# Sync-queue waits around the residual reload of `x1` in stage A

A Trainium2 kernel in raw Bass, reviewed for correctness before it was run.

## The reference

~~~python
import numpy as np
import jax
import jax.numpy as jnp
def _softmax(x, axis=-1):
    return jax.nn.softmax(x, axis=axis)
def _gelu(x):
    return jax.nn.gelu(x, approximate=True)
def _silu(x):
    return jax.nn.silu(x)
def _sigmoid(x):
    return jax.nn.sigmoid(x)
def _layernorm(x, axis=-1, eps=1e-05):
    m = jnp.mean(x, axis=axis, keepdims=True)
    v = jnp.var(x, axis=axis, keepdims=True)
    return (x - m) / jnp.sqrt(v + eps)
def _scatter_add(tgt, idx, src, axis=0):
    return tgt.at[idx].add(src)
def _segment_sum(src, seg, n):
    return jax.ops.segment_sum(src, seg, n)
kernel_name = 'mk_flamingo_gated_d1_seqx_r4_6e78ff'
def setup_inputs(seed: int=0):
    np.random.seed(seed)
    _w = jnp.asarray
    def _rec_inputs():
        import jax
        import jax.numpy as jnp
        _rk = jax.random.key(seed)
        x = 7.22e-05 + 1 * jax.random.normal(jax.random.fold_in(_rk, 1), (16, 256, 512), jnp.float32)
        _lenS = 256 - jax.random.randint(jax.random.fold_in(_rk, 7), (16,), 0, max(1, 256 // 4) + 1, jnp.int32)
        _lenS2 = 256 - jax.random.randint(jax.random.fold_in(_rk, 8), (16,), 0, max(1, 256 // 4) + 1, jnp.int32)
        _ctx_512P = jax.random.normal(jax.random.fold_in(_rk, 11), (16, 16, 128), jnp.float32)
        _ctx_512c = jax.random.dirichlet(jax.random.fold_in(_rk, 511), 0.3 * jnp.ones((16,), jnp.float32), (16, 256))
        _ctx_512t = jnp.einsum('bsk,bkd->bsd', _ctx_512c, _ctx_512P)
        _ctx_512t = _ctx_512t * jax.lax.rsqrt(jnp.mean(jnp.square(_ctx_512t)) + 1e-12) * 0.953939
        ctx_512 = -0.000514642 + 1.00011 * (_ctx_512t + 0.3 * jax.random.normal(jax.random.fold_in(_rk, 611), (16, 256, 128), jnp.float32))
        _g = jax.random.normal(jax.random.fold_in(_rk, 9001), (2, 1), jnp.float32)
        _g = jnp.sign(_g) * jnp.maximum(jnp.abs(_g), 1.0) + (_g == 0) * 1.0
        g_xattn = _g[0]
        g_ffn = _g[1]
        return (x, ctx_512, g_xattn, g_ffn)
    x, ctx_512, g_xattn, g_ffn = _rec_inputs()
    def _L0_xattn_setup():
        import jax, jax.numpy as jnp
        import numpy as np
        B, S, H, NH, L = (2, 512, 512, 16, 128)
        HD = H // NH
        key = jax.random.key(seed)
        k1, k2, k3, k4, k5 = jax.random.split(key, 5)
        scale = 0.02
        return {'q': jax.random.normal(k1, (B, S, H), dtype=jnp.float32), 'latent_kv': jax.random.normal(k2, (B, S, L), dtype=jnp.float32), 'Wq': jax.random.normal(k3, (H, H), dtype=jnp.float32) * scale, 'Wkv_expand': jax.random.normal(k4, (2 * H, L), dtype=jnp.float32) * scale, 'Wout': jax.random.normal(k5, (H, H), dtype=jnp.float32) * scale}
    _L0_xattn_all = _L0_xattn_setup()
    _L0_xattn_in = {k: v for k, v in _L0_xattn_all.items() if k in ('Wq', 'Wkv_expand', 'Wout')}
    del _L0_xattn_all
    def _L0_ffn_setup():
        import jax, jax.numpy as jnp
        import numpy as np
        QMAX = 127.0
        EPS = 1e-08
        def _quant_dequant(v, axis):
            scale = jnp.max(jnp.abs(v), axis=axis, keepdims=True) / QMAX
            scale = jnp.maximum(scale, EPS)
            q = jnp.clip(jnp.round(v / scale), -QMAX, QMAX)
            return q * scale
        def _ste(v, axis):
            return v + jax.lax.stop_gradient(_quant_dequant(v, axis) - v)
        key = jax.random.key(seed)
        k1, k2, k3 = jax.random.split(key, 3)
        H, I = (512, 1408)
        x = jax.random.normal(k1, (4, 512, H), dtype=jnp.float32)
        w_gate_up = jax.random.normal(k2, (2 * I, H), dtype=jnp.float32) * H ** (-0.5)
        w_down = jax.random.normal(k3, (H, I), dtype=jnp.float32) * I ** (-0.5)
        return {'x': x, 'w_gate_up': w_gate_up, 'w_down': w_down}
    _L0_ffn_all = _L0_ffn_setup()
    _L0_ffn_in = {k: v for k, v in _L0_ffn_all.items() if k in ('w_gate_up', 'w_down')}
    del _L0_ffn_all
    return {'x': x, 'ctx_512': ctx_512, 'g_xattn': g_xattn, 'g_ffn': g_ffn, 'L0_xattn_Wq': _L0_xattn_in['Wq'], 'L0_xattn_Wkv_expand': _L0_xattn_in['Wkv_expand'], 'L0_xattn_Wout': _L0_xattn_in['Wout'], 'L0_ffn_w_gate_up': _L0_ffn_in['w_gate_up'], 'L0_ffn_w_down': _L0_ffn_in['w_down']}
def reference(x, ctx_512, g_xattn, g_ffn, L0_xattn_Wq, L0_xattn_Wkv_expand, L0_xattn_Wout, L0_ffn_w_gate_up, L0_ffn_w_down):
    import jax
    import jax.numpy as jnp
    def _L0_xattn_ref(q, latent_kv, Wq, Wkv_expand, Wout):
        import jax, jax.numpy as jnp
        import numpy as np
        B, S, H, NH, L = (2, 512, 512, 16, 128)
        HD = H // NH
        b, sq, _ = q.shape
        sk = latent_kv.shape[1]
        qp = q @ Wq.T
        kv = latent_kv @ Wkv_expand.T
        k, v = jnp.split(kv, 2, axis=-1)
        qh = qp.reshape(b, sq, NH, HD).transpose(0, 2, 1, 3)
        kh = k.reshape(b, sk, NH, HD).transpose(0, 2, 1, 3)
        vh = v.reshape(b, sk, NH, HD).transpose(0, 2, 1, 3)
        inv_sqrt_d = 1.0 / jnp.sqrt(jnp.float32(HD))
        scores = jnp.einsum('bhqd,bhkd->bhqk', qh, kh) * inv_sqrt_d
        causal = jnp.tril(jnp.ones((sq, sk), dtype=bool))
        scores = jnp.where(causal, scores, jnp.finfo(scores.dtype).min)
        attn = jax.nn.softmax(scores, axis=-1)
        out = jnp.einsum('bhqk,bhkd->bhqd', attn, vh)
        out = out.transpose(0, 2, 1, 3).reshape(b, sq, H)
        return out @ Wout.T
    def _L0_ffn_ref(x, w_gate_up, w_down):
        import jax, jax.numpy as jnp
        import numpy as np
        QMAX = 127.0
        EPS = 1e-08
        def _quant_dequant(v, axis):
            scale = jnp.max(jnp.abs(v), axis=axis, keepdims=True) / QMAX
            scale = jnp.maximum(scale, EPS)
            q = jnp.clip(jnp.round(v / scale), -QMAX, QMAX)
            return q * scale
        def _ste(v, axis):
            return v + jax.lax.stop_gradient(_quant_dequant(v, axis) - v)
        I = w_down.shape[1]
        xq = _ste(x, axis=-1)
        w1q = _ste(w_gate_up, axis=-1)
        gate_up = jnp.einsum('bsh,oh->bso', xq, w1q)
        gate, up = (gate_up[..., :I], gate_up[..., I:])
        h = jax.nn.silu(gate) * up
        hq = _ste(h, axis=-1)
        w2q = _ste(w_down, axis=-1)
        return jnp.einsum('bsi,oi->bso', hq, w2q)
    x = x + jnp.tanh(g_xattn[0]) * _L0_xattn_ref(_layernorm(x, axis=-1), ctx_512, L0_xattn_Wq, L0_xattn_Wkv_expand, L0_xattn_Wout)
    x = x + jnp.tanh(g_ffn[0]) * _L0_ffn_ref(_layernorm(x, axis=-1), L0_ffn_w_gate_up, L0_ffn_w_down)
    return x
_drawn_inputs = setup_inputs
def setup_inputs(seed=0):
    import zlib
    import numpy as np
    out = dict(_drawn_inputs(seed))
    spreads = {}
    factors = {'L0_xattn_Wq': 17.048}
    for name, (base, spread) in spreads.items():
        noise = np.random.default_rng([zlib.crc32(name.encode()), seed]).standard_normal(out[name].shape)
        drawn = base * np.exp(spread * noise) if base else spread * noise
        out[name] = jnp.asarray(drawn.astype(out[name].dtype))
    for name, factor in factors.items():
        out[name] = (out[name] * factor).astype(out[name].dtype)
    return out
~~~

## The kernel before

This version passed the check below.

Parts that the change does not touch are left out, as marked.

~~~python
from contextlib import ExitStack
import concourse.bass as bass
from concourse import mybir
F32 = mybir.dt.float32
F32R = mybir.dt.float32r
BF16 = mybir.dt.bfloat16
ALU = mybir.AluOpType
ACT = mybir.ActivationFunctionType
AX = mybir.AxisListType
P = 128
HD = 32
BLOCKS = 4
DMA = 16
ROUND = 12582912.0
QMAX = 127.0
QEPS = 1e-8
LNEPS = 1e-5
MASKED = -1e37
LOWEST = -3e38
def wait_for(eng, sem, count):
    if isinstance(count, int) and count <= 0:
        return
    eng.wait_ge(sem, count)
def stand_alone(eng, passed):
    eng.sem_inc(passed, 1)
def gated_block(nc, x, ctxT, g_xattn, g_ffn, WqT, WkvT, WoT, w1, w2, out):
    B, S, H = x.shape
    L = ctxT.shape[0]
    I = w2.shape[1]
    ST = S // P
    KH = H // P
    NHEAD = H // HD
    GROUPS = NHEAD // BLOCKS
    PAIRS = NHEAD // 2
    CAUSAL = S + P
    NT = B * ST
    W1T = 2 * I // P
    IT = I // P
    SCALE = float(HD) ** -0.5
    assert L == P and ST == 2 and KH == 4 and GROUPS == 4 and 2 * H <= 1024
    CHUNKS = [(0, 512), (512, 512), (1024, I - 1024)]
    HALVES = [(0, 6), (6, IT - 6)]
    MOVES = 3 * BLOCKS
    x1_scratch = nc.dram_tensor("x1_scratch", (NT, P, H), F32, kind="Internal").ap()
    xq_scratch = nc.dram_tensor("xq_scratch", (NT, P, H), BF16, kind="Internal").ap()
    w1_scratch = nc.dram_tensor("w1_scratch", (P, KH, 2 * I), BF16, kind="Internal").ap()
    w2_scratch = nc.dram_tensor("w2_scratch", (P, IT, H), BF16, kind="Internal").ap()
    with ExitStack() as top:
        def place(stack):
            return lambda name, shape, dt: stack.enter_context(nc.sbuf_tensor(name, shape, dt))
        def sem(name):
            return top.enter_context(nc.semaphore(name))
        keep = place(top)
        psum = top.enter_context(nc.psum_tensor("psum", [P, 8, 512], F32))
        def bank16(k):
            return psum[:, k, :].bitcast(BF16)
        passed = {n: sem(n + "_passed") for n in ("sp", "pool", "dve")}
        ident = keep("ident", [P, P], F32)
        ident16 = keep("ident16", [P, P], BF16)
        ones = keep("ones", [P, P], F32)
        round_bias = keep("round_bias", [P, 1], F32)
        w_scale = keep("w_scale", [P, W1T + KH], F32)
        x_scale = keep("x_scale", [P, NT, 2], F32)
        gates = keep("gates", [P, 2], F32)
        stage_a = ExitStack()
        inA = place(stage_a)
        wq_hi = inA("wq_hi", [P, KH, H], F32R)
        wq_lo = inA("wq_lo", [P, KH, H], F32R)
        wo_hi = inA("wo_hi", [P, KH, H], F32R)
        wo_lo = inA("wo_lo", [P, KH, H], F32R)
        wkv_hi = inA("wkv_hi", [P, 2 * H], F32R)
        wkv_lo = inA("wkv_lo", [P, 2 * H], F32R)
        mask = inA("mask", [P, S], F32)
        spread = inA("spread", [P, GROUPS, P], F32R)
        one_in_4 = inA("one_in_4", [P, GROUPS, HD], F32)
        lo_rows = inA("lo_rows", [P, 1], F32)
        neg_half = inA("neg_half", [P, 1], F32)
        lo_tab = inA("lo_tab", [P, GROUPS * BLOCKS], F32)
        graw = inA("graw", [P, 2], F32)
        xln = inA("xln", [P, ST, H], F32)
        xT_hi = inA("xT_hi", [P, KH, S], F32R)
        xT_lo = inA("xT_lo", [P, KH, S], F32R)
        both = inA("both", [P, KH, S], F32)
        craw = inA("craw", [P, S], F32)
        c_hi = inA("c_hi", [P, S], F32R)
        c_lo = inA("c_lo", [P, S], F32R)
        q_hi = inA("q_hi", [P, KH, S], F32R)
        q_lo = inA("q_lo", [P, KH, S], F32R)
        k_hi = inA("k_hi", [P, KH, S], F32R)
        k_lo = inA("k_lo", [P, KH, S], F32R)
        qs = inA("qs", [P, 2, NHEAD, S], F32R)
        ks = inA("ks", [P, 2, NHEAD, S], F32R)
        v = inA("v", [P, 2, ST, H], F32)
        junk = inA("junk", [P, 2, S], F32)
        mx = inA("mx", [P, 2, ST, NHEAD], F32)
        nm = inA("nm", [P, ST, 2, NHEAD], F32R)
        nmT = inA("nmT", [2 * NHEAD, S], F32R)
        prob = inA("prob", [P, 2, 2, CAUSAL // P, 2, P], F32)
        u = inA("u", [P, GROUPS, S], F32)
        o_hi = inA("o_hi", [P, GROUPS, S], F32R)
        o_lo = inA("o_lo", [P, GROUPS, S], F32R)
        rec = inA("rec", [P, S], F32)
        rec_hi = inA("rec_hi", [P, S], F32R)
        rec2 = inA("rec2", [P, S], F32R)
        x1 = inA("x1", [P, ST, H], F32)
        xn2 = inA("xn2", [P, ST, H], F32)
        xq = inA("xq", [P, ST, H], BF16)
        xqT = inA("xqT", [P, ST, KH, P], BF16)
        wrow = inA("wrow", [P, I], F32)
        wint = inA("wint", [P, I], BF16)
        wintT = inA("wintT", [P, IT, P], BF16)
        wmax = inA("wmax", [P, 2], F32)
        wstep = inA("wstep", [P, 2], F32)
        winv = inA("winv", [P, 2], F32)
        st1 = inA("st1", [P, ST, 6], F32)
        mv1 = inA("mv1", [P, ST, 2], F32)
        ve1 = inA("ve1", [P, ST], F32)
        rs1 = inA("rs1", [P, ST], F32)
        nb1 = inA("nb1", [P, ST], F32)
        st2 = inA("st2", [P, ST, 6], F32)
        mv2 = inA("mv2", [P, ST, 2], F32)
        ve2 = inA("ve2", [P, ST], F32)
        rs2 = inA("rs2", [P, ST], F32)
        nb2 = inA("nb2", [P, ST], F32)
        am2 = inA("am2", [P, ST], F32)
        sx2 = inA("sx2", [P, ST], F32)
        ri2 = inA("ri2", [P, ST], F32)
        wq_raw = v[:].rearrange("p a t h -> p (a t) h")
        flat = prob[:].rearrange("p a b k h q -> p (a b k h q)")
        wo_raw = flat[:, 0:KH * H].rearrange("p (k h) -> p k h", k=KH)
        wkv_raw = flat[:, KH * H:(KH + 2) * H]
        spread_f = u[:].rearrange("p g c -> p (g c)")[:, 0:GROUPS * P]
        names = """wq_in wkv_in wo_in g_in const sel table split high gate w_loaded w_max w_step w_inv w_kept w_mag
            w_int w_done w_copied w_stored x_loaded c_loaded xres_loaded q_moved k_moved m_moved x1_stored xq_stored
            ones_set t_done q_done k_done v_done s_done mt_done st_done pv_done bc_done o_done xt_done
            t_hi o_hi q_hi k_hi mt_copied v_copied exp_done u_copied xn2_done xh_done
            t_lo t_copied k_copied max_done nm_hi nm_lo on_done o_lo q_lo k_lo x1_done xt_copied rec_done rec_hi rec_split
            st1 mv1 st2 mv2 am2 sx2 sxk ri2
            c_hi c_split sel_done ve1 rs1 nb1 ve2 rs2 nb2 xm_done xq_done""".split()
        s = {n: sem("a_" + n) for n in names}
        def present(batch):
            return not isinstance(batch, int) or 0 <= batch < B
        PIECES = KH + W1T // 2
        w1_rows = w1.rearrange("(m t p) h -> m p t h", t=2, p=P)
        w1_cols = w1_scratch.rearrange("p k (m t c) -> m p t k c", t=2, c=P)
        def is_piece(i):
            return not isinstance(i, int) or 0 <= i < PIECES
        def of_w2(i):
            return isinstance(i, int) and i < KH
        def halves(i):
            return HALVES if of_w2(i) else [(0, KH), (KH, KH)]
        WORK = [("K", 0, 1), ("K", 1, 1), ("V", 0, 1), ("V", 1, 1), ("BC", 0, -1), ("BC", 1, -1), ("Q", 0, 1),
                ("XT", 0, -2), ("XT", 1, -2), ("O", 0, -1), ("O", 1, -1), ("Q", 1, 1), ("T", 0, 2), ("T", 1, 2),
                ("W", 0, 1), ("W", 1, 1)]
        FREED = {"T": "t_copied", "BC": "on_done", "Q": "q_lo", "K": "k_copied", "O": "x1_done", "V": "v_copied",
                 "XT": "xt_copied", "W": "w_copied"}
        BANK = {w[:2]: 6 + i % 2 for i, w in enumerate(WORK)}
        def work_bank(pe, b, what, t):
            i = [w[:2] for w in WORK].index((what, t))
            at, slot = i, b
            while True:
                at -= 2
                if at < 0:
                    at, slot = at + len(WORK), slot - 1
                    if isinstance(slot, int) and slot < -3:
                        break
                w, k, d = WORK[at]
                if is_piece(slot + d) if w == "W" else present(slot + d):
                    wait_for(pe, s[FREED[w]], 2 * (slot + d) + k + 1)
                    break
            return BANK[what, t]
        LOOP = (3, 11)
        def run_slots(eng, slot):
            for b in range(-3, LOOP[0]):
                slot(b, b % 2, b // 2)
            with eng.Fori(0, (LOOP[1] - LOOP[0]) // 2) as i:
                for d in range(2):
                    slot(2 * i + LOOP[0] + d, (LOOP[0] + d) % 2, i + (LOOP[0] + d) // 2)
            for b in range(LOOP[1], B + 2):
                slot(b, b % 2, b // 2)
        x_tok = x.rearrange("b (t p) h -> b p t h", p=P)
        c_bat = ctxT.rearrange("l (b s) -> b l s", s=S)
        x1_bat = x1_scratch.rearrange("(b t) p h -> b p t h", t=ST)
        xq_bat = xq_scratch.rearrange("(b t) p h -> b p t h", t=ST)
        with nc.Block() as block:
            @block.sync
            def _(sp):
                def spread_heads(hi, lo, dst, order, moved, sem_hi, sem_lo, batch, par):
                    for part in sorted(set(order)):
                        src, ready = ((hi, sem_hi), (lo, sem_lo))[part]
                        sp.wait_ge(ready, 2 * batch + 2)
                        for piece in [k for k in range(3) if order[k] == part]:
                            for j in range(BLOCKS):
                                sp.dma_start(dst[HD * piece:HD * (piece + 1), par, GROUPS * j:GROUPS * (j + 1), :].bitcast(F32),
                                             src[HD * j:HD * (j + 1), :, :].bitcast(F32)).then_inc(moved, DMA)
                def load_piece(i):
                    if of_w2(i):
                        sp.dma_start(wrow[:], w2[i * P:(i + 1) * P, :]).then_inc(s["w_loaded"], DMA)
                    else:
                        sp.dma_start(wrow[:, 0:2 * H].rearrange("p (t h) -> p t h", t=2), w1_rows[i - KH]).then_inc(s["w_loaded"], DMA)
                sp.dma_start(xln[:], x_tok[0]).then_inc(s["x_loaded"], DMA)
                sp.dma_start(wkv_raw, WkvT).then_inc(s["wkv_in"], DMA)
                sp.dma_start(craw[:], c_bat[0]).then_inc(s["c_loaded"], DMA)
                sp.dma_start(wq_raw, WqT.rearrange("(k p) n -> p k n", p=P)).then_inc(s["wq_in"], DMA)
                sp.dma_start(wo_raw, WoT.rearrange("(k p) n -> p k n", p=P)).then_inc(s["wo_in"], DMA)
                sp.dma_start(graw[:, 0:1], g_xattn.rearrange("(a b) -> a b", a=1).broadcast_to((P, 1))).then_inc(s["g_in"], DMA)
                sp.dma_start(graw[:, 1:2], g_ffn.rearrange("(a b) -> a b", a=1).broadcast_to((P, 1))).then_inc(s["g_in"], DMA)
                load_piece(0)
                def slot(b, par, turn):
                    nb, tb = b + 1, b - 1
                    if present(nb):
                        wait_for(sp, s["st_done"], PAIRS * (nb - 1))
                        stand_alone(sp, passed["sp"])
                        spread_heads(k_hi, k_lo, ks, (0, 1, 0), s["k_moved"], s["k_hi"], s["k_lo"], nb, 1 - par)
                    if present(b - 2):
                        sp.wait_ge(s["xt_copied"], 2 * (b - 2) + 2)
                        stand_alone(sp, passed["sp"])
                        sp.dma_start(xq_bat[b - 2], xqT[:].rearrange("p t k c -> p t (k c)")).then_inc(s["xq_stored"], DMA)
                    if present(tb):
                        sp.wait_ge(s["x1_done"], 2 * tb + 2)
                        sp.dma_start(x1_bat[tb], x1[:]).then_inc(s["x1_stored"], DMA)
                    if present(nb):
                        spread_heads(q_hi, q_lo, qs, (0, 0, 1), s["q_moved"], s["q_hi"], s["q_lo"], nb, 1 - par)
                    if present(b + 3) and not (isinstance(b, int) and b == -3):
                        sp.wait_ge(s["c_split"], b + 3)
                        stand_alone(sp, passed["sp"])
                        sp.dma_start(craw[:], c_bat[b + 3]).then_inc(s["c_loaded"], DMA)
                    if present(b):
                        stand_alone(sp, passed["sp"])
                        wait_for(sp, s["xn2_done"], 2 * b)
                        wait_for(sp, s["x1_stored"], DMA * b)
                        stand_alone(sp, passed["sp"])
                        sp.dma_start(x1[:], x_tok[b]).then_inc(s["xres_loaded"], DMA)
                    if is_piece(b + 3) and not (isinstance(b, int) and b == -3):
                        sp.wait_ge(s["w_int"], b + 3)
                        stand_alone(sp, passed["sp"])
                        load_piece(b + 3)
                    if present(b + 3) and not (isinstance(b, int) and b == -3):
                        sp.wait_ge(s["t_done"], 2 * (b + 3))
                        stand_alone(sp, passed["sp"])
                        sp.dma_start(xln[:], x_tok[b + 3]).then_inc(s["x_loaded"], DMA)
                    if is_piece(b + 1):
                        for k, (j0, nj) in enumerate(halves(b + 1)):
                            sp.wait_ge(s["w_copied"], 2 * (b + 1) + k + 1)
                            stand_alone(sp, passed["sp"])
                            if of_w2(b + 1):
                                dst = w2_scratch[:, j0:j0 + nj, (b + 1) * P:(b + 2) * P]
                            else:
                                dst = w1_cols[b + 1 - KH][:, k]
                            sp.dma_start(dst, wintT[:, j0:j0 + nj, :]).then_inc(s["w_stored"], DMA)
                run_slots(sp, slot)
                sp.wait_ge(s["w_stored"], 2 * DMA * PIECES)
                sp.wait_ge(s["x1_stored"], DMA * B)
                sp.wait_ge(s["xq_stored"], DMA * B)
            @block.gpsimd
            def _(pool):
                pool.memset(ident[:], 0.0).then_inc(s["const"], 1)
                pool.memset(mask[:], 0.0).then_inc(s["const"], 1)
                pool.memset(neg_half[:], -0.5).then_inc(s["const"], 1)
                pool.memset(lo_tab[:], 0.0).then_inc(s["const"], 1)
                pool.memset(spread_f, 0.0).then_inc(s["const"], 1)
                pool.memset(one_in_4[:], 0.0).then_inc(s["const"], 1)
                pool.memset(ones[:], 1.0).then_inc(s["const"], 1)
                pool.wait_ge(s["const"], 7)
                pool.affine_select(out=ident[:], in_=ident[:], compare_op=ALU.not_equal, fill=1.0, base=0,
                                   pattern=[[1, P]], channel_multiplier=-1).then_inc(s["sel"], 1)
                def tables():
                    pool.affine_select(out=mask[:, P:S], in_=mask[:, P:S], compare_op=ALU.is_ge, fill=MASKED, base=0,
                                       pattern=[[-1, P]], channel_multiplier=1).then_inc(s["sel"], 1)
                    for g in range(GROUPS):
                        for o in range(0, HD, GROUPS):
                            last = pool.memset(one_in_4[:, g, o + g:o + g + 1], 1.0)
                    last.then_inc(s["sel"], 1)
                    pool.affine_select(out=lo_tab[:].rearrange("p (g j) -> p g j", j=BLOCKS),
                                       in_=lo_tab[:].rearrange("p (g j) -> p g j", j=BLOCKS),
                                       compare_op=ALU.not_equal, fill=-1.0, base=-GROUPS,
                                       pattern=[[-1, GROUPS], [-HD, BLOCKS]], channel_multiplier=1).then_inc(s["sel"], 1)
                    sv = spread_f.rearrange("p (g j m) -> p g j m", g=GROUPS, m=HD)
                    for n, lo in enumerate((0, GROUPS)):
                        pool.affine_select(out=sv, in_=sv, compare_op=ALU.not_equal, fill=1.0, base=-lo,
                                           pattern=[[-1, GROUPS], [-HD, BLOCKS], [0, HD]],
                                           channel_multiplier=1).then_inc(s["sel"], 1)
                        pool.wait_ge(s["sel"], 5 + n)
                def rsqrt(mv, ve, rs, nb, n, t, count):
                    pool.wait_ge(s["mv" + n], count)
                    stand_alone(pool, passed["pool"])
                    pool.tensor_scalar(ve[:, t:t + 1], mv[:, t, 1:2], 1.0, LNEPS, ALU.mult, ALU.add).then_inc(s["ve" + n], 1)
                    pool.wait_ge(s["ve" + n], count)
                    pool.tensor_tensor(rs[:, t:t + 1], ve[:, t:t + 1], neg_half[:], ALU.pow).then_inc(s["rs" + n], 1)
                    pool.wait_ge(s["rs" + n], count)
                    stand_alone(pool, passed["pool"])
                    pool.tensor_scalar(nb[:, t:t + 1], mv[:, t, 0:1], rs[:, t:t + 1], -1.0, ALU.mult, ALU.mult).then_inc(s["nb" + n], 1)
                def slot(b, par, turn):
                    tb = b - 1
                    def select(pair):
                        if present(b):
                            pool.wait_ge(s["exp_done"], PAIRS * b + pair + 1)
                            stand_alone(pool, passed["pool"])
                            blk = prob[:, (pair // 2) % 2, pair % 2, 0:2, :, :].rearrange("p k h q -> p (k h) q")
                            pool.affine_select(out=blk, in_=blk, compare_op=ALU.is_ge, fill=0.0, base=0,
                                               pattern=[[0, 4], [1, P]], channel_multiplier=-1).then_inc(s["sel_done"], 1)
                    def low_t(t):
                        if present(b + 2):
                            pool.wait_ge(s["t_copied"], 2 * (b + 2) + t + 1)
                            wait_for(pool, s["q_done"], 2 * (b + 2))
                            o = slice(t * P, (t + 1) * P)
                            pool.tensor_tensor(xT_lo[:, :, o], both[:, :, o], xT_hi[:, :, o].bitcast(F32),
                                               ALU.subtract).then_inc(s["t_lo"], 1)
                    def quantise(t):
                        if present(tb):
                            pool.wait_ge(s["ri2"], 2 * tb + t + 1)
                            stand_alone(pool, passed["pool"])
                            pool.tensor_scalar(xn2[:, t, :], xn2[:, t, :], ri2[:, t:t + 1], ROUND,
                                               ALU.mult, ALU.add).then_inc(s["xm_done"], 1)
                            pool.wait_ge(s["xm_done"], 2 * tb + t + 1)
                            wait_for(pool, s["xt_done"], 2 * tb)
                            stand_alone(pool, passed["pool"])
                            pool.tensor_scalar(xq[:, t, :], xn2[:, t, :], 1.0, -ROUND,
                                               ALU.mult, ALU.add).then_inc(s["xq_done"], 1)
                    if isinstance(b, int) and b == -1:
                        tables()
                    if present(b + 1):
                        for m in range(2):
                            pool.wait_ge(s["k_copied"], 2 * (b + 1) + m + 1)
                            wait_for(pool, s["k_moved"], DMA * MOVES * (b + 1))
                            pool.tensor_tensor(k_lo[:, 2 * m:2 * m + 2, :], both[:, 2 * m:2 * m + 2, :],
                                               k_hi[:, 2 * m:2 * m + 2, :].bitcast(F32), ALU.subtract).then_inc(s["k_lo"], 1)
                    if present(tb):
                        for k in range(2):
                            pool.wait_ge(s["o_hi"], 2 * tb + k + 1)
                            wait_for(pool, s["o_done"], 2 * tb)
                            pool.tensor_tensor(o_lo[:, 2 * k:2 * k + 2, :], u[:, 2 * k:2 * k + 2, :],
                                               o_hi[:, 2 * k:2 * k + 2, :].bitcast(F32), ALU.subtract).then_inc(s["o_lo"], 1)
                    if present(b + 2):
                        pool.wait_ge(s["c_loaded"], DMA * (b + 3))
                        wait_for(pool, s["v_done"], 2 * (b + 2))
                        stand_alone(pool, passed["pool"])
                        pool.tensor_scalar(c_hi[:], craw[:], 1.0, 0.0, ALU.mult, ALU.add).then_inc(s["c_hi"], 1)
                        pool.wait_ge(s["c_hi"], b + 3)
                        pool.tensor_tensor(c_lo[:], craw[:], c_hi[:].bitcast(F32), ALU.subtract).then_inc(s["c_split"], 1)
                        wait_for(pool, s["xh_done"], 2 * (b + 2))
                        for t in range(ST):
                            rsqrt(mv1, ve1, rs1, nb1, "1", t, 2 * (b + 2) + t + 1)
                    if present(tb):
                        wait_for(pool, s["xn2_done"], 2 * tb)
                        rsqrt(mv2, ve2, rs2, nb2, "2", 0, 2 * tb + 1)
                    select(0)
                    select(1)
                    if present(tb):
                        rsqrt(mv2, ve2, rs2, nb2, "2", 1, 2 * tb + 2)
                    select(2)
                    select(3)
                    low_t(0)
                    select(4)
                    select(5)
                    low_t(1)
                    select(6)
                    select(7)
                    if is_piece(b + 2):
                        n = I if of_w2(b + 2) else 2 * H
                        pool.wait_ge(s["w_mag"], b + 3)
                        wait_for(pool, s["w_done"], 2 * (b + 2))
                        stand_alone(pool, passed["pool"])
                        pool.tensor_scalar(wint[:, 0:n], wrow[:, 0:n], 1.0, -ROUND, ALU.mult, ALU.add).then_inc(s["w_int"], 1)
                    quantise(0)
                    quantise(1)
                run_slots(pool, slot)
            @block.scalar
            def _(act):
                def high_weights(name, hi, raw):
                    act.wait_ge(s[name + "_in"], DMA)
                    act.activation(hi[:], raw, ACT.Copy).then_inc(s["high"], 1)
                high_weights("wkv", wkv_hi, wkv_raw)
                high_weights("wq", wq_hi, wq_raw)
                def slot(b, par, turn):
                    nb, tb = b + 1, b - 1
                    if isinstance(b, int) and b == -1:
                        high_weights("wo", wo_hi, wo_raw)
                        act.wait_ge(s["g_in"], 2 * DMA)
                        act.activation(gates[:], graw[:], ACT.Tanh).then_inc(s["gate"], 1)
                    if isinstance(b, int) and b == 0:
                        act.wait_ge(s["split"], 3)
                        act.wait_ge(s["table"], 2)
                    def high_q(m):
                        if present(nb):
                            act.wait_ge(s["q_done"], 2 * nb + m + 1)
                            wait_for(act, s["q_moved"], DMA * MOVES * nb)
                            act.activation(q_hi[:, 2 * m:2 * m + 2, :],
                                           psum[:, BANK["Q", m], :].rearrange("p (g c) -> p g c", c=S), ACT.Copy).then_inc(s["q_hi"], 1)
                    if present(nb):
                        for m in range(2):
                            bank = psum[:, BANK["K", m], :].rearrange("p (g c) -> p g c", c=S)
                            act.wait_ge(s["k_done"], 2 * nb + m + 1)
                            wait_for(act, s["k_moved"], DMA * MOVES * nb)
                            act.activation(k_hi[:, 2 * m:2 * m + 2, :], bank, ACT.Copy).then_inc(s["k_hi"], 1)
                            wait_for(act, s["k_lo"], 2 * nb)
                            act.wait_ge(s["t_lo"], 2 * (nb + 1))
                            act.activation(both[:, 2 * m:2 * m + 2, :], bank, ACT.Copy).then_inc(s["k_copied"], 1)
                        for t in range(ST):
                            act.wait_ge(s["v_done"], 2 * nb + t + 1)
                            wait_for(act, s["pv_done"], GROUPS * (nb - 1))
                            if isinstance(nb, int) and nb == 0:
                                act.wait_ge(s["split"], 2)
                            act.activation(v[:, 1 - par, t, :], psum[:, BANK["V", t], :], ACT.Copy).then_inc(s["v_copied"], 1)
                    if present(tb):
                        for k in range(2):
                            act.wait_ge(s["on_done"], 2 * tb + k + 1)
                            wait_for(act, s["o_done"], 2 * tb)
                            act.activation(o_hi[:, 2 * k:2 * k + 2, :], u[:, 2 * k:2 * k + 2, :], ACT.Copy).then_inc(s["o_hi"], 1)
                    high_q(0)
                    if present(b - 2):
                        for t in range(ST):
                            act.wait_ge(s["xt_done"], 2 * (b - 2) + t + 1)
                            wait_for(act, s["xq_stored"], DMA * (b - 2))
                            act.activation(xqT[:, t, :, :].rearrange("p k c -> p (k c)"), bank16(BANK["XT", t])[:, 0:H],
                                           ACT.Copy).then_inc(s["xt_copied"], 1)
                    if present(b):
                        act.wait_ge(s["mt_done"], b + 1)
                        wait_for(act, s["m_moved"], 2 * DMA * b)
                        act.activation(nmT[:], psum[0:2 * NHEAD, 0, 0:S], ACT.Copy).then_inc(s["mt_copied"], 1)
                        act.wait_ge(s["mt_copied"], b + 1)
                        wait_for(act, s["st_done"], PAIRS * (b - 1))
                        for part in range(2):
                            act.dma_start(qs[3 * HD + part:3 * HD + part + 1, par, :, :].bitcast(F32),
                                          nmT[NHEAD * part:NHEAD * (part + 1), :].bitcast(F32)).then_inc(s["m_moved"], DMA)
                    def norm1(t):
                        if present(b + 2):
                            act.wait_ge(s["nb1"], 2 * (b + 2) + t + 1)
                            act.activation(xln[:, t, :], xln[:, t, :], ACT.Identity, scale=rs1[:, t:t + 1],
                                           bias=nb1[:, t:t + 1]).then_inc(s["xh_done"], 1)
                    def high_t(t):
                        if present(b + 2):
# ... lines 433 to 439 left out
                    def norm2(t):
                        if present(tb):
                            act.wait_ge(s["nb2"], 2 * tb + t + 1)
                            wait_for(act, s["xq_done"], 2 * tb)
                            act.activation(xn2[:, t, :], x1[:, t, :], ACT.Identity, scale=rs2[:, t:t + 1],
                                           bias=nb2[:, t:t + 1]).then_inc(s["xn2_done"], 1)
                    def exps(pair):
                        if present(b):
# ... lines 448 to 492 left out
            def _(dve):
# ... lines 494 to 500 left out
                def slot(b, par, turn):
# ... lines 502 to 510 left out
                    def maxima(first, heads):
                        if present(b):
                            for h in range(first, first + heads):
                                for t in range(ST):
# ... lines 515 to 517 left out
                                    wait_for(dve, s["max_done"], 2 * NHEAD * b + n - 1)
                                    stand_alone(dve, passed["dve"])
                                    cols = slice(0, P) if t == 0 else slice(P, CAUSAL)
                                    m = mask[:, P:S] if t == 0 else mask[:]
# ... lines 522 to 560 left out
                    if present(b + 2):
                        dve.wait_ge(s["x_loaded"], DMA * (b + 3))
                        for t in range(ST):
                            dve.bn_stats(st1[:, t, :], xln[:, t, :]).then_inc(s["st1"], 1)
                            dve.wait_ge(s["st1"], 2 * (b + 2) + t + 1)
                            wait_for(dve, s["nb1"], 2 * (b + 2))
                            stand_alone(dve, passed["dve"])
                            dve.bn_aggr(mv1[:, t, :], st1[:, t, :]).then_inc(s["mv1"], 1)
                    def residual(t):
                        if present(tb):
# ... lines 571 to 578 left out
                            wait_for(dve, s["nb2"], 2 * tb)
                            stand_alone(dve, passed["dve"])
                            dve.bn_aggr(mv2[:, t, :], st2[:, t, :]).then_inc(s["mv2"], 1)
                    def step(t):
                        if present(tb):
                            n = 2 * tb + t + 1
                            dve.wait_ge(s["xn2_done"], n)
                            dve.tensor_reduce(am2[:, t:t + 1], xn2[:, t, :], AX.X, ALU.max,
                                              apply_absolute_value=True).then_inc(s["am2"], 1)
# ... lines 588 to 620 left out
            def _(pe):
# ... lines 622 to 627 left out
                def slot(b, par, turn):
# ... lines 629 to 646 left out
                    def scores(first):
                        if present(b):
# ... lines 649 to 651 left out
                            for h in range(first, first + 4):
# ... lines 653 to 656 left out
                                K = 3 * HD
# ... lines 658 to 707 left out
                    def score_pair(pair):
# ... lines 709 to 713 left out
                        K = 3 * HD + 2
# ... lines 715 to 815 left out
        FLOOP = (8, NT - 4)
# ... lines 817 to 826 left out
        NW = W1T + KH
        NSTEPS = -(-NW // 4) + (1 if W1T % 4 else 0)
        with nc.Block() as block:
            @block.sync
            def _(sp):
# ... lines 832 to 837 left out
                def slot(t, r, turn, lap):
                    if is_tile(t + 2):
                        wait_for(sp, f["gu_done"], 6 * (t - 1))
                        stand_alone(sp, passed["sp"])
                        load_x(t + 2, (r + 2) % 4)
                    if is_tile(t - 3):
                        wait_for(sp, f["out_done"], t - 4)
                        stand_alone(sp, passed["sp"])
                        sp.dma_start(x1b[:, (r - 3) % 2], x1_scratch[t - 3]).then_inc(f[f"x1_loaded{(r - 3) % 2}"], DMA)
                    if is_tile(t - 4):
# ... lines 848 to 853 left out
            def _(pool):
                def slot(t, r, turn, lap):
# ... lines 856 to 863 left out
                    if is_tile(t - 1):
                        pool.wait_ge(f["hm_done"], t)
                        wait_for(pool, f["ht_done"], 2 * (t - 2))
                        stand_alone(pool, passed["pool"])
                        pool.tensor_scalar(hq[:, (r - 1) % 2, :], up[:, (r - 1) % 2, :], 1.0, -ROUND,
                                           ALU.mult, ALU.add).then_inc(f["hq_done"], 1)
# ... lines 870 to 1008 left out
def kernel(x, ctx_512, g_xattn, g_ffn, L0_xattn_Wq, L0_xattn_Wkv_expand, L0_xattn_Wout, L0_ffn_w_gate_up,
# ... lines 1010 to 1027 left out
    args = [nc.dram_tensor(n, a.shape, mybir.dt.from_np(a.dtype), kind="ExternalInput").ap()
            for n, a in arrays.items()]
    out = nc.dram_tensor("out_dram", x.shape, F32, kind="ExternalOutput").ap()
# ... lines 1031 to 1034 left out
~~~

## The change

The sync queue reloads `x1` with the next batch's residual rows once the previous batch has left the buffer. This version gates the reload on `x1_stored`, the completion of the store of `x1` to scratch. It takes the separate `xn2_done` wait out of the in-order sync queue, so the reload can be issued earlier and the queue reaches its later loads sooner. A stand-alone instruction takes the place of the removed wait.

~~~diff
--- before.py
+++ after.py
@@ -226,10 +226,10 @@
                         stand_alone(sp, passed["sp"])
                         sp.dma_start(craw[:], c_bat[b + 3]).then_inc(s["c_loaded"], DMA)
                     if present(b):
                         stand_alone(sp, passed["sp"])
-                        wait_for(sp, s["xn2_done"], 2 * b)
                         wait_for(sp, s["x1_stored"], DMA * b)
+                        stand_alone(sp, passed["sp"])
                         stand_alone(sp, passed["sp"])
                         sp.dma_start(x1[:], x_tok[b]).then_inc(s["xres_loaded"], DMA)
                     if is_piece(b + 3) and not (isinstance(b, int) and b == -3):
                         sp.wait_ge(s["w_int"], b + 3)
~~~

## The check

The check is the build for the chip, then a run in the instruction-level simulator with its race detector on. The run must end, and the outputs must be finite and agree with the reference within bounds. The ways it can end:

A. it passes
B. a data race: two accesses to the same memory (SBUF, PSUM or DRAM) that nothing orders, a PSUM bank conflict among them
C. a semaphore race: a wait that different increments can meet, or an increment or clear that is not ordered with a wait and can change what the wait sees
D. deadlock or hang: instructions wait on each other for ever, whether the build finds the cycle, the simulator stops, or the run times out
E. NaN or inf turns up in an output or on the way
F. wrong values: finite, but they differ from the reference by more than the check allows
G. a read of memory that was never written or still holds another tile's data, or an access out of bounds
H. the build refuses the kernel: no space, an operand or instruction that the hardware rules do not allow, or a check of the builder such as low-precision accumulation
I. the chip stops the program with an error

## The review, before the run

**Users of `x1` (one buffer, `[P, ST, H]`, no parity index).** For batch `tb = b-1`, all in slot `b`:
- DVE `residual(t)` updates it and raises `x1_done`.
- The sync queue stores it to `x1_bat[tb]` (`x1_stored`).
- DVE takes the statistics `st2`/`mv2` of it.
- ACT `norm2(t)` reads `x1[:, t, :]` into `xn2` and raises `xn2_done`.

In the same slot `b`, the sync queue overwrites all of it with `sp.dma_start(x1[:], x_tok[b])`. That write therefore needs the store and `norm2` finished.

**What the remaining wait covers.** `wait_for(sp, s["x1_stored"], DMA * b)` counts b stores of 16, so it proves that batch b-1 was stored. The store itself waits only for `x1_done >= 2*tb+2`.

`norm2` is on another branch: `x1_done`, `bn_aggr` on DVE (`mv2`), `rsqrt(mv2, …)` on Pool (`nb2`), then ACT. Nothing on that branch leads to `x1_stored`. The removed `xn2_done >= 2*b` was its join: two increments per batch, b batches.

**Could another sync wait imply it?** In middle slots the queue first passes `spread_heads(q_hi, q_lo, …)` for `nb` and `c_split >= b+3`.
- `c_split` precedes `rsqrt(… "2" …)` in Pool's order, so it does not help.
- `q_hi`/`q_lo` could help only if the hidden ACT or DVE schedule puts the second Q half after `norm2(1)`. The shown code cannot settle this.

The last batch settles the question. With B = 16 and b = 15, nb = 16 is absent, so the K and Q spreads are skipped. `present(b + 3)` is false, so the `craw` branch is skipped too. Before the reload, slot 15 has only these waits:
- `xt_copied >= 28`, raised by ACT ahead of `norm2` in its slot;
- `x1_done >= 30`, upstream of `norm2`;
- `x1_stored >= 240`.

PIECES = 4 + 11 = 15, so the `w_copied` waits end in slot 13. Slot 14 has nothing about batch 14's `norm2`, which runs in slot 15. So the DMA write of x for batch 15 and ACT's read of `x1` for batch 14 are unordered, whatever the hidden lines contain.

**Is the window real?** The second half is late. Pool runs `rsqrt(mv2, …, 1, …)` only after `select(0)` and `select(1)`, which wait for `exp_done` of pairs 0 and 1. The store moves 512 KiB, a few microseconds, and may well finish first. `norm2(1)` would then normalise batch 15's raw x instead of batch 14's residual, and `xq` would be wrong. The Trainium skill's "Trainium Architecture — The Big Picture" says engines run independently and only semaphores order them, so likely timing gives no protection.

**Checked and safe.**
- Store then reload: `x1_stored` still orders the store's read of `x1` before the overwrite. The write to `x1_scratch` is untouched.
- Reload then residual: `xres_loaded` still rises by 16 per batch, so its counts are unchanged.
- `xn2` reuse: `norm2` still waits for `xq_done`, and Pool's own `xn2_done` wait remains.
- Deadlock: a wait was removed and none added. `xn2_done` still has consumers in Pool and DVE.
- Semaphore race: `x1_stored` has one store in flight at a time. The extra `stand_alone` adds one to `passed["sp"]` per batch, and no shown line waits on that semaphore.
- Shapes, dtypes, allocations, PSUM banks and matmul flags are unchanged. Every byte was written before, so stale reads are finite and NaN is unlikely.

**Least trusted place:** `wait_for(sp, s["x1_stored"], DMA * b)` as the only guard of the `x1` reload, at b = 15 above all. The detector should report ACT's read, or DVE's statistics read, against this DMA write before any value comparison.

Chances: A 6%, B 88%, C 1%, D 1%, E 0.5%, F 3%, G 0.3%, H 0.1%, I 0.1%.

Forecast: B.

## The result

The version failed with a data race.

~~~text
RaceCondition: Single-core race (core 0)
WRITE(x1) without proper synchronization with prior op READ(x1) which is Activation instruction #83, but this WRITE is only synchronized with Activation instructions through #77. The current op is SDMA packets on HWDGE queue of SP (qSPDynamicHW) engines 0,1,2,3,4,5,6,7,8,9,10,11,12,13,14,15 (#96 on engine 0).
Prior Instruction I-2041 : ACT Activation wait:S[a_nb2]>=1 out=[dt.float32@xn2_set:[[1024, 128], [1, 512]]] in=[dt.float32@x1_set:[[1024, 128], [1, 512]], dt.float32@nb2_set:[[2, 128], [1, 1]], dt.float32@rs2_set:[[2, 128], [1, 1]], 0] func=ActivationFunctionType.Identity  update:S[a_xn2_done]++1
Current Instruction I-200 :  SP DMACopy out=[dt.float32@x1_set:[[1024, 128], [512, 2], [1, 512]]] in=[dt.float32@x_dram_set+131072:[[512, 128], [65536, 2], [1, 512]]] queue=qSPDynamicHW mode=Copy oob_is_err=True cce_op=AluOpType.bypass single_packet=False ant_dge_precooked=True  update:S[a_xres_loaded]+=16
~~~

## The repair

A later version passed the same check. Against the failing version:

~~~diff
--- before.py
+++ after.py
@@ -220,21 +220,21 @@
                         sp.wait_ge(s["x1_done"], 2 * tb + 2)
                         sp.dma_start(x1_bat[tb], x1[:]).then_inc(s["x1_stored"], DMA)
                     if present(nb):
                         spread_heads(q_hi, q_lo, qs, (0, 0, 1), s["q_moved"], s["q_hi"], s["q_lo"], nb, 1 - par)
                     if present(b + 3) and not (isinstance(b, int) and b == -3):
                         sp.wait_ge(s["c_split"], b + 3)
                         stand_alone(sp, passed["sp"])
                         sp.dma_start(craw[:], c_bat[b + 3]).then_inc(s["c_loaded"], DMA)
                     if present(b):
+                        wait_for(sp, s["xn2_done"], 2 * b)
                         stand_alone(sp, passed["sp"])
                         wait_for(sp, s["x1_stored"], DMA * b)
-                        stand_alone(sp, passed["sp"])
                         stand_alone(sp, passed["sp"])
                         sp.dma_start(x1[:], x_tok[b]).then_inc(s["xres_loaded"], DMA)
                     if is_piece(b + 3) and not (isinstance(b, int) and b == -3):
                         sp.wait_ge(s["w_int"], b + 3)
                         stand_alone(sp, passed["sp"])
                         load_piece(b + 3)
                     if present(b + 3) and not (isinstance(b, int) and b == -3):
                         sp.wait_ge(s["t_done"], 2 * (b + 3))
                         stand_alone(sp, passed["sp"])
~~~

## Why

**Fault.** `x1` is a single buffer with no parity index. In slot b the sync queue overwrites all of it with `sp.dma_start(x1[:], x_tok[b])`. Besides the DVE statistics, which lie upstream of `norm2`, two other readers still need the previous batch: the store to `x1_bat[tb]` and `norm2(t)` on ACT, with `tb = b - 1`. The change deleted `wait_for(sp, s["xn2_done"], 2 * b)` and left `wait_for(sp, s["x1_stored"], DMA * b)`, which answers only for the store.

**The trip, counted.**
- One batch of `x` is 256 × 512 = 131072 elements, so `x_dram_set+131072` is `x_tok[1]`, the reload at b = 1.
- The ACT read waits for `a_nb2` at 1. `norm2` waits for `2 * tb + t + 1`, so tb = 0 and t = 0. Its `x1` operand has no column offset, which fits the first half.
- Slot 1 is therefore the first slot in which the reload can overwrite a live batch. Slot 0 has no earlier batch, and `wait_for` returns at once there for a count of 0.

**What the queue knows at that DMA.** `x1_stored >= 16` proves that batch 0 was stored. The store waited for `x1_done >= 2`, which lies upstream of `norm2`. From there the `norm2` branch runs through `mv2` on DVE and `nb2` on Pool to ACT, and it never joins the store.

The other sync waits of slot 1 include `k_hi`, `q_hi`, `q_lo` and `c_split >= 4`. The tool sums them up: the write is "only synchronized with Activation instructions through #77", and the read is #83. So the `q_hi >= 6` wait for batch 2 does not cover `norm2(0)` of batch 0 either.

**Repair.** The curing line is the restored `wait_for(sp, s["xn2_done"], 2 * b)`. `norm2` raises `xn2_done` once per half, so 2·b means both halves of every batch through b − 1. At b = 1 the sync queue waits for 2, which is after both ACT reads of batch 0. The wait stands ahead of the DMA in the same queue, so this is a real ordering and does not merely silence the check.

It also covers the statistics reads. The `nb2` that `norm2` waits for comes after `mv2`, and `bn_aggr` computes that from `st2`.

The rest of the repair has nothing to do with the race. The wait now stands before the first `stand_alone` rather than after it, and the surplus third `stand_alone` is gone. That call only does `eng.sem_inc(passed, 1)` on its own queue and waits for no other engine, so the one put in place of the wait did not hold the reload back for ACT. In both passing versions the wait comes before the reload.

**Not settled.**
- Which ACT instruction is #77 cannot be counted, because part of the ACT stream is left out.
- The message calls the ACT read the prior op, so it does not show that the new data overtook the read in that run, nor that any value was wrong.
- The report names one pair. Whether the second half, the DVE statistics read or later trips would also be reported was not run.

## On a chip

Yes, it could do harm: nothing holds the reload back until ACT has read `x1`, so a late `norm2` would normalise the next batch's raw rows, with finite wrong values and no error. This rests on the code and on the Trainium skill's "Trainium Architecture — The Big Picture", which says that engines run in parallel and are ordered only by semaphores. Whether chip timing would in fact let the DMA land first was not run.

## The review in hindsight

The review was right in letter and cause. The deciding step was to list the store and `norm2` as readers of `x1` and see that "Nothing on that branch leads to `x1_stored`", so that the removed wait was the only join.

Its use of b = 15 was sound: with nb = 16 absent, the shown waits leave the hole open there, given that `x1_done`, whose increment is in a left-out DVE line, rises ahead of `norm2`. It left the middle slots open because `q_hi`/`q_lo` might have covered `norm2`. The tool's #77 against #83 closes that: at b = 1 they do not.

Two places differ from the report without being wrong. "at b = 15 above all" points at the last trip, although b = 1 is the first slot in which the reload can clobber a live batch, and that is where the tool fired. The timing argument also dwells on `norm2(1)`, while the reported read is `norm2(0)`: the removed count of 2·b covered both halves.

## What to carry to other kernels

Before dropping a wait that guards the reuse of a buffer, list every reader of the old contents and find for each one an ordering that remains, such as a semaphore that rises after its read and that a remaining wait covers, directly or through a chain of waits. A completed store shows that the store has read the buffer, not that a second reader on another engine has, unless a wait ahead of the store covers that reader; without one, that reader needs an ordering of its own. A stand-alone increment on the waiting queue does not make that queue wait for other engines, so it cannot take a wait's place. When waits elsewhere might imply the order, work out both the first trip that reuses the buffer and the last, where many of those waits fall away.
